# A change to a kernel

A Trainium2 kernel in Tile for eight cores. Each change is traced through the code before it is run; then its result is given, and at the end why.

## The inputs

From the reference program:

~~~python
kernel_name = 'mk_adaln_d1_jaxref_r8_f9d887'
~~~

The reference program's inputs, by name, type and shape, before any split over the cores:

~~~text
L0_attn_x: bfloat16 [4, 1024, 256]
L0_attn_Wq: bfloat16 [256, 256]
L0_attn_Wk: bfloat16 [256, 64]
L0_attn_Wv: bfloat16 [256, 64]
L0_attn_Wout: bfloat16 [256, 256]
L0_ffn_gate_w: bfloat16 [64, 256]
L0_ffn_gate_bias: bfloat16 [64]
L0_ffn_w1: bfloat16 [64, 64, 256]
L0_ffn_w2: bfloat16 [64, 256, 64]
L0_ffn_shared_up: bfloat16 [256, 256]
L0_ffn_shared_down: bfloat16 [256, 256]
L0_c: bfloat16 [4, 256]
L0_wmod: bfloat16 [256, 1536]
~~~

## The kernel

This version passes the check below.

~~~python
import numpy as np
from contextlib import ExitStack
import concourse.bass as bass
import concourse.tile as tile
from concourse import mybir
from ml_dtypes import bfloat16 as npbf16
BF = mybir.dt.bfloat16
F32 = mybir.dt.float32
ACT = mybir.ActivationFunctionType
ALU = mybir.AluOpType
def input_shard_spec():
    return {
        "L0_attn_x": (("core_a", "core_b"), None, None),
        "L0_c": (("core_a", "core_b"), None),
    }
def _consts():
    ident = np.eye(128, dtype=np.float32)
    rot = np.zeros((128, 128), np.float32)
    sel = np.zeros((128, 128), np.float32)
    e16 = np.zeros((128, 128), np.float32)
    for kh in range(4):
        o = 32 * kh
        for d in range(8):
            rot[o + d + 8, o + d] = -1.0
            rot[o + d, o + d + 8] = 1.0
        sel[o + 16, kh] = 1.0
        e16[0, o + 16] = 1.0
    frac = np.arange(0, 16, 2, dtype=np.float32) / np.float32(16)
    ts = np.float32(10000.0) ** frac
    ang = np.arange(1024, dtype=np.float32)[:, None] * (np.float32(1.0) / ts)[None, :]
    cs = np.zeros((128, 2, 1024), np.float32)
    for kh in range(4):
        for d in range(16):
            cs[32 * kh + d, 0] = np.cos(ang[:, d % 8])
            cs[32 * kh + d, 1] = np.sin(ang[:, d % 8])
        cs[32 * kh + 16, 0] = 1.0
    cs2 = np.stack([cs, np.concatenate([cs[:, :, 512:], cs[:, :, :512]], axis=2)], axis=0)
    aug = np.arange(128) % 32 == 16
    onesk = np.ones((128, 128), np.float32)
    onesk[aug, :] = 0.0
    onesk[:, aug] = 0.0
    pack = np.concatenate([ident, rot, sel, e16, onesk], axis=1).astype(npbf16)
    epsc = np.zeros((128, 7), np.float32)
    epsc[:, 0] = 1e-5
    epsc[:, 1] = 1e-6
    epsc[:, 2] = np.where(aug, 1.0, 1e-6)
    epsc[:, 3] = np.where((np.arange(128) // 32) % 2 == 0, 0.0, -30000.0)
    epsc[:, 4] = np.where((np.arange(128) // 32) % 2 == 1, 0.0, -30000.0)
    epsc[:, 5] = (np.arange(128) // 32) % 2 == 0
    epsc[:, 6] = (np.arange(128) // 32) % 2 == 1
    ex = np.zeros((128, 32, 2, 64), np.float32)
    for e in range(64):
        ex[e, e % 32, e // 32, :] = 1.0
    return ident, pack, cs2.reshape(2 * 128, 2048).astype(npbf16), epsc, ex.reshape(128, 4096).astype(npbf16)
def kernel(tc, ins, outs):
    nc = tc.nc
    P = 128
    x, c_in = ins["L0_attn_x"], ins["L0_c"]
    out = outs[0]
    ident_np, pack_np, cs_np, eps_np, ex_np = _consts()
    ident32_d = nc.inline_tensor(ident_np, name="ident32")
    pack_d = nc.inline_tensor(pack_np, name="packc")
    cs_d = nc.inline_tensor(cs_np, name="cossin")
    eps_d = nc.inline_tensor(eps_np, name="epsc")
    ex_d = nc.inline_tensor(ex_np, name="expand")
    E = mybir.EngineType
    nc.scalar.preload_act_table_set("natural_log_exp_and_others")
    pid = nc.sync.partition_id()
    half = pid % 2
    with ExitStack() as es:
        cp = es.enter_context(tc.tile_pool(name="const", bufs=1))
        wk = es.enter_context(tc.tile_pool(name="work", bufs=2))
        pp = es.enter_context(tc.tile_pool(name="probs", bufs=4))
        dr = es.enter_context(tc.tile_pool(name="dram", bufs=2, space=bass.MemoryType.DRAM))
        psS = es.enter_context(tc.psum_pool(name="psS", bufs=2))
        psA = es.enter_context(tc.psum_pool(name="psA", bufs=1))
        psH = es.enter_context(tc.psum_pool(name="psH", bufs=1))
        psY = es.enter_context(tc.psum_pool(name="psY", bufs=1))
        psM = es.enter_context(tc.psum_pool(name="psM", bufs=1))
        bank = {"a": psA, "h": psH, "y": psY, "m": psM}
        def ps(tag, shape, dt, name):
            return bank[tag].tile(shape, dt, name=name, tag=tag)
        es.enter_context(tc.manual_schedule(engines={E.PE, E.Activation, E.DVE, E.Pool, E.SP}))
        mm = nc.tensor.matmul
        cT = cp.tile([P, 2], BF, name="cT")
        with nc.allow_non_contiguous_dma(reason="tiny"):
            nc.scalar.dma_start(out=cT[:], in_=c_in[0, :].rearrange("(k p) -> p k", p=P))
        wmod = cp.tile([P, 2, 1536], BF, name="wmod")
        wmv = ins["L0_wmod"].rearrange("(k p) m -> p k m", p=P)
        nc.scalar.dma_start(out=wmod[:, :, 0:512], in_=wmv[:, :, 0:512])
        eps = cp.tile([P, 7], F32, name="eps")
        nc.scalar.dma_start(out=eps[:], in_=eps_d[:, :])
        xt = cp.tile([P, 8, 256], BF, name="xt")
        nc.sync.dma_start(out=xt[:, 0:4, :], in_=x[0, bass.ds(half * 512, 512), :].rearrange("(t p) c -> p t c", p=P))
        nc.sync.dma_start(out=xt[:, 4:8, :], in_=x[0, bass.ds((1 - half) * 512, 512), :].rearrange("(t p) c -> p t c", p=P))
        pack = cp.tile([P, 640], BF, name="pack")
        nc.sync.dma_start(out=pack[:], in_=pack_d[:, :])
        ident, rot, sel, e16, onesk = (pack[:, 128 * i : 128 * i + 128] for i in range(5))
        wkv = cp.tile([P, 2, 2, 64], BF, name="wkv")
        nc.sync.dma_start(out=wkv[:, :, 0, :], in_=ins["L0_attn_Wk"].rearrange("(k p) m -> p k m", p=P))
        wqn = cp.tile([P, 2, 256], BF, name="wqn")
        nc.sync.dma_start(out=wqn[:], in_=ins["L0_attn_Wq"].rearrange("(k p) m -> p k m", p=P))
        cs = cp.tile([P, 2, 1024], BF, name="cs")
        nc.sync.dma_start(out=cs[:].rearrange("p a b -> p (a b)"), in_=cs_d[bass.ds(half * 128, 128), :])
        nc.sync.dma_start(out=wkv[:, :, 1, :], in_=ins["L0_attn_Wv"].rearrange("(k p) m -> p k m", p=P))
        nc.sync.dma_start(out=wmod[:, :, 512:1536], in_=wmv[:, :, 512:1536])
        wo = cp.tile([P, 4, 256], BF, name="wo")
        wo_v = ins["L0_attn_Wout"].rearrange("(kh g d) c -> kh d g c", kh=4, g=4)
        ones = cp.tile([P, 512], BF, name="ones")
        nc.vector.memset(ones[:], 1.0)
        wt_ = psS.tile([P, 2, 512], F32, name="warmup", tag="s")
        def warm(n, w=None):
            for _ in range(n):
                mm(wt_[:, 0, :] if w is None else w, lhsT=ones[:, 0:128], rhs=ones[:], start=True, stop=True)
        wkp = cp.tile([P, 2, 2, 4, 32], BF, name="wkp")
        nc.vector.memset(wkp[:], 0.0)
        wq = cp.tile([P, 2, 2, 4, 4, 32], BF, name="wq")
        nc.vector.memset(wq[:], 0.0)
        nc.vector.memset(wo[:], 0.0)
        va = cp.tile([P, 8, 4, 32], BF, name="va")
        nc.gpsimd.memset(va[:], 1.0)
        for kh in range(4):
            nc.sync.dma_start(out=wo[32 * kh : 32 * kh + 16, :, :], in_=wo_v[kh])
        w2d = [dr.tile([256, 1024], BF, name=f"w2d{q}", tag=f"w2d{q}", bufs=1) for q in range(4)]
        for q in range(4):
            nc.sync.dma_start(out=w2d[q][:, :].rearrange("h (e i) -> h e i", e=16), in_=ins["L0_ffn_w2"][16 * q : 16 * q + 16].rearrange("e h i -> h e i"))
        ident32 = cp.tile([P, 128], F32, name="ident32")
        nc.sync.dma_start(out=ident32[:], in_=ident32_d[:, :])
        bias = cp.tile([P, 64], BF, name="bias")
        nc.sync.dma_start(out=bias[:], in_=ins["L0_ffn_gate_bias"][:].partition_broadcast(P))
        w1T = cp.tile([P, 2, 34 * 128], BF, name="w1T")
        w2T = cp.tile([P, 34, 256], BF, name="w2T")
        gwT = cp.tile([P, 2, 64], BF, name="gwT")
        nc.sync.dma_start_transpose(out=gwT[:], in_=ins["L0_ffn_gate_w"][:, :])
        w1f = ins["L0_ffn_w1"].rearrange("e i h -> (e i) h")
        for q in range(4):
            nc.sync.dma_start_transpose(out=w1T[:, :, q * 1024 : (q + 1) * 1024], in_=w1f[q * 1024 : (q + 1) * 1024, :])
        nc.sync.dma_start_transpose(out=w1T[:, :, 4096:4352], in_=ins["L0_ffn_shared_up"][:, :])
        nc.sync.dma_start_transpose(out=w2T[:, 32:34, :], in_=ins["L0_ffn_shared_down"][:, :])
        for q in range(4):
            nc.sync.dma_start_transpose(out=w2T[:, 8 * q : 8 * q + 8, :], in_=w2d[q][:, :])
        ex = cp.tile([P, 32, 128], BF, name="ex")
        nc.sync.dma_start(out=ex[:].rearrange("p a b -> p (a b)"), in_=ex_d[:, :])
        wkv_k = wkv[:, :, 0, :].rearrange("p k (h d) -> p k h d", h=4)
        nc.gpsimd.tensor_copy(wkp[:, :, 0, :, 0:16], wkv_k)
        nc.gpsimd.tensor_copy(wkp[:, :, 1, :, 8:16], wkv_k[:, :, :, 0:8])
        nc.gpsimd.tensor_scalar(wkp[:, :, 1, :, 0:8], wkv_k[:, :, :, 8:16], -1.0, None, op0=ALU.mult)
        sce = cp.tile([P, 2], F32, name="sce")
        nc.scalar.activation(sce[:], cT[:], ACT.Exp, scale=-1.0)
        wqv = [wqn[:, k, :].rearrange("p (h g d) -> p g h d", h=4, g=4) for k in range(2)]
        for k in range(2):
            nc.scalar.copy(wq[:, k, 0, :, :, 0:16], wqv[k])
            nc.gpsimd.tensor_copy(wq[:, k, 1, :, :, 8:16], wqv[k][:, :, :, 0:8])
            nc.gpsimd.tensor_scalar(wq[:, k, 1, :, :, 0:8], wqv[k][:, :, :, 8:16], -1.0, None, op0=ALU.mult)
        sc = cp.tile([P, 2], BF, name="sc")
        modc = cp.tile([P, 8], F32, name="modc")
        gg = cp.tile([P, 2, 256], F32, name="gg")
        wog = cp.tile([P, 4, 256], BF, name="wog")
        def modcols(lo, cols, tag):
            mps = ps(tag, [P, 4], F32, "mps")
            for j, cb_ in enumerate(cols):
                for k in range(2):
                    mm(mps[:, j : j + 1], lhsT=wmod[:, k, cb_ * 128 : cb_ * 128 + 128], rhs=sc[:, k : k + 1], start=(k == 0), stop=(k == 1))
            return lambda: (
                nc.vector.tensor_copy(modc[:, lo : lo + 2], mps[:, 0:2]),
                nc.vector.tensor_scalar(modc[:, lo + 2 : lo + 4], mps[:, 2:4], 1.0, None, op0=ALU.add),
            )
        st = cp.tile([P, 8, 6], F32, name="st")
        mv = cp.tile([P, 8, 2], F32, name="mv")
        rs = cp.tile([P, 8], F32, name="rs")
        xn = wk.tile([P, 8, 256], BF, name="xn", tag="w2r", bufs=3)
        hT = cp.tile([P, 2, 1024], BF, name="hT")
        kTh = [cp.tile([P, 1024], BF, name=f"kT{i}") for i in range(2)]
        def k_fin(i, t1, ri, lo):
            nc.vector.tensor_tensor(kTh[i][:, lo : lo + 512], t1[:, 0, :], ri[:], op=ALU.mult)
        qT = cp.tile([P, 4, 4, 128], BF, name="qT")
        def bn(t):
            nc.vector.bn_stats(st[:, t, :], xt[:, t, :])
        def ag(t):
            nc.vector.bn_aggr(mv[:, t, :], st[:, t, :])
        def rstd(hf):
            s_ = slice(hf * 4, hf * 4 + 4)
            nc.scalar.activation(rs[:, s_], mv[:, s_, 1], ACT.Ln, bias=eps[:, 0:1])
            nc.scalar.activation(rs[:, s_], rs[:, s_], ACT.Exp, scale=-0.5)
        def xnorm(u, eng):
            eng.tensor_scalar(xn[:, u, :], xt[:, u, :], mv[:, u, 0:1], rs[:, u : u + 1], op0=ALU.subtract, op1=ALU.mult)
        def transposes(hf, k, tag):
            tp = ps(tag, [P, 512], BF, "tp")
            for t in range(4):
                nc.tensor.transpose(tp[:, t * 128 : t * 128 + 128], xn[:, hf * 4 + t, k * 128 : k * 128 + 128], ident)
            return tp
        def hT_dve(hf, k, tp):
            nc.vector.tensor_scalar(hT[:, k, hf * 512 : hf * 512 + 512], tp[:], modc[:, 2 + k : 3 + k], modc[:, k : k + 1], op0=ALU.mult, op1=ALU.add)
        def hT_act(hf, k, tp):
            nc.scalar.activation(hT[:, k, hf * 512 : hf * 512 + 512], tp[:], ACT.Identity, scale=modc[:, 2 + k : 3 + k], bias=modc[:, k : k + 1])
        def kproj(hf, rt, dst):
            if rt == 0:
                mm(dst, lhsT=e16, rhs=ones[:], start=True, stop=False)
            for k in range(2):
                mm(dst, lhsT=wkp[:, k, rt, :, :].rearrange("p h d -> p (h d)"), rhs=hT[:, k, hf * 512 : hf * 512 + 512], start=(k == 0 and rt == 1), stop=(k == 1))
        def vproj(hf, tag):
            vp = ps(tag, [P, 4, 64], F32, "vp")
            for t in range(4):
                for k in range(2):
                    mm(vp[:, t, :], lhsT=hT[:, k, hf * 512 + t * 128 : hf * 512 + t * 128 + 128], rhs=wkv[:, k, 1, :], start=(k == 0), stop=(k == 1))
            return vp
        def v_evac(hf, vp):
            nc.vector.tensor_copy(va[:, hf * 4 : hf * 4 + 4, :, 0:16], vp[:].rearrange("p t (h d) -> p t h d", h=4))
        def rope_mults(nm, plain, rotd, n, w, tok0, pool_t2):
            t1 = wk.tile([P, n, w], BF, name="t1" + nm, tag="t1")
            t2 = wk.tile([P, n, w], BF, name="t2" + nm, tag="t2")
            csb = [cs[:, i, tok0 : tok0 + w].unsqueeze(1).broadcast_to([P, n, w]) for i in range(2)]
            (nc.gpsimd if pool_t2 else nc.vector).tensor_tensor(t2[:], rotd.rearrange("p (n w) -> p n w", n=n), csb[1], op=ALU.mult)
            nc.vector.tensor_tensor(t1[:], plain.rearrange("p (n w) -> p n w", n=n), csb[0], op=ALU.mult)
            return t1, t2
        def rope_sum(t1, t2, eng=None):
            (eng or nc.vector).tensor_tensor(t1[:], t1[:], t2[:], op=ALU.add)
        def sumsq(sq, n, tag, w):
            ss = ps(tag, [P, w], F32, "ss")
            for g in range(n):
                mm(ss[:], lhsT=onesk, rhs=sq[:, g * w : g * w + w], start=(g == 0), stop=(g == n - 1))
            return ss
        def rinv_ln(ss, w, dim):
            ri = wk.tile([P, w], F32, name="ri", tag=f"ri{w}", bufs=1 if w == 512 else 2)
            nc.scalar.activation(ri[:], ss[:], ACT.Ln, scale=1.0 / dim, bias=eps[:, 2:3])
            return ri
        nn = cp.tile([P, 3, 512], BF, name="nn")
        nk2 = nn[:, 0:2, :].rearrange("p a t -> p (a t)")
        nq2 = nn[:, 2, :].rearrange("p (c t) -> p c t", c=4)
        def norm2(dst, ss, ri, eng=None):
            nc.vector.tensor_tensor(dst, ss[:], ri[:], op=ALU.mult)
            (eng or nc.gpsimd).tensor_tensor(dst, dst, ri[:], op=ALU.mult)
        def rinv_exp(ri, w, off=None):
            rib = wk.tile([P, w], BF, name="rib", tag=f"rib{w}", bufs=4 if w == 128 else 2)
            nc.scalar.activation(rib[:], ri[:], ACT.Exp, scale=-0.5, bias=0.0 if off is None else eps[:, 3 + off : 4 + off])
            return rib
        s_tiles, p_tiles, av_tiles = {}, {}, {}
        def S(n, s=None):
            if n >= 64:
                return
            c, kb, hp = n // 16, (n % 16) // 2, n % 2
            if s is None:
                s = psS.tile([P, 2, 512], F32, name="s", tag="s")
            for h2 in range(2):
                o = 64 * h2
                mm(s[:, h2, :], lhsT=kTh[hp][o : o + 64, kb * 128 : kb * 128 + 128], rhs=qT[o : o + 64, c, :, :].rearrange("p g t -> p (g t)"), start=True, stop=True)
            s_tiles[n] = s
        def EXP(n):
            hp = n % 2
            if hp == 0:
                p_tiles[n // 2] = pp.tile([P, 4, 512], BF, name="pt", tag="pt")
            pt = p_tiles[n // 2]
            nc.scalar.activation(pt[:, 2 * hp : 2 * hp + 2, :], s_tiles.pop(n)[:], ACT.Exp, scale=0.25)
        def AV(kk):
            c, kb = kk // 8, kk % 8
            if kb == 0:
                av_tiles[c] = ps("a", [P, 512], F32, "av")
            av, pt = av_tiles[c], p_tiles.pop(kk)
            for kh in range(4):
                mm(av[32 * kh : 32 * kh + 32, :], lhsT=va[:, kb, kh, :], rhs=pt[:, 2 * (kh % 2) + kh // 2, :], start=(kb == 0), stop=(kb == 7), tile_position=(0, 32 * kh))
        x1s, x2bs, st_ = {}, {}, {}
        def c_avs(c):
            avs = wk.tile([P, 4, 128], BF, name="avs", tag="avs")
            nc.vector.tensor_copy(avs[:].rearrange("p g t -> p (g t)"), av_tiles.pop(c)[:])
            st_["avs"] = avs
        def c_dn(c):
            avs = st_["avs"]
            dn = ps("m", [P, 4, 4], F32, "dn")
            for g in range(4):
                mm(dn[:, g, :], lhsT=avs[:, g, :], rhs=sel[:, 0:4], start=True, stop=True)
            rec = wk.tile([P, 4, 4], F32, name="rec", tag="rec")
            nc.vector.reciprocal(rec[:], dn[:])
            recb = wk.tile([P, 4, 4, 32], BF, name="recb", tag="recb")
            nc.vector.tensor_copy(recb[:], rec[:].unsqueeze(3).broadcast_to([P, 4, 4, 32]))
            st_["recb"] = recb
        def c_db(c):
            avs, recb = st_["avs"], st_["recb"]
            db = ps("m", [P, 4, 128], F32, "db")
            for g in range(4):
                mm(db[:, g, :], lhsT=recb[:, g, :, :].rearrange("p a b -> p (a b)"), rhs=ident, start=True, stop=True)
            enc = wk.tile([P, 4, 128], BF, name="enc", tag="enc")
            nc.vector.tensor_tensor(enc[:], avs[:], db[:], op=ALU.mult)
            st_["enc"] = enc
        def c_ap(c):
            enc = st_["enc"]
            ap = ps("m", [P, 256], F32, "ap")
            for g in range(4):
                mm(ap[:], lhsT=enc[:, g, :], rhs=wog[:, g, :], start=(g == 0), stop=(g == 3))
            x1 = wk.tile([P, 256], F32, name="x1", tag="x1", bufs=3)
            nc.vector.tensor_tensor(x1[:], ap[:], xt[:, c, :], op=ALU.add)
            x1s[c] = x1
            st2 = wk.tile([P, 6], F32, name="st2", tag="st2")
            mv2 = wk.tile([P, 2], F32, name="mv2", tag="mv2")
            nc.vector.bn_stats(st2[:], x1[:])
            nc.vector.bn_aggr(mv2[:], st2[:])
            st_["mv2"] = mv2
        def c_rs(c):
            r2s = wk.tile([P, 1], F32, name="r2s", tag="r2s")
            nc.scalar.activation(r2s[:], st_["mv2"][:, 1:2], ACT.Ln, bias=eps[:, 0:1])
            nc.scalar.activation(r2s[:], r2s[:], ACT.Exp, scale=-0.5)
            st_["r2s"] = r2s
        def c_x2(c):
            x2 = wk.tile([P, 256], F32, name="x2", tag="x2", bufs=1)
            nc.vector.tensor_scalar(x2[:], x1s[c][:], st_["mv2"][:, 0:1], st_["r2s"][:], op0=ALU.subtract, op1=ALU.mult)
            st_["x2"] = x2
        def c_tp2(c):
            x2 = st_["x2"]
            if c == 3:
                tps = [ps(t_, [P, 128], F32, "tp2") for t_ in "mh"]
                tps = [t_[:] for t_ in tps]
            else:
                tp = ps("m", [P, 2, 128], F32, "tp2")
                tps = [tp[:, k, :] for k in range(2)]
            for k in range(2):
                nc.tensor.transpose(tps[k], x2[:, k * 128 : k * 128 + 128], ident32[:])
            x2f = wk.tile([P, 2, 128], F32, name="x2f", tag="x2f", bufs=1)
            x2b = wk.tile([P, 2, 128], BF, name="x2b", tag="x2b")
            for k in range(2):
                if c == 3 and k == 1:
                    nc.scalar.activation(x2f[:, k, :], tps[k], ACT.Identity, scale=modc[:, 6 + k : 7 + k], bias=modc[:, 4 + k : 5 + k])
                else:
                    nc.vector.tensor_scalar(x2f[:, k, :], tps[k], modc[:, 6 + k : 7 + k], modc[:, 4 + k : 5 + k], op0=ALU.mult, op1=ALU.add)
            if c == 3:
                nc.vector.tensor_copy(x2b[:, 0, :], x2f[:, 0, :])
                nc.scalar.copy(x2b[:, 1, :], x2f[:, 1, :])
            else:
                nc.vector.tensor_copy(x2b[:], x2f[:])
            x2bs[c] = x2b
            st_["x2f"] = x2f
        gw32 = cp.tile([P, 2, 64], F32, name="gw32")
        def c_lg(c):
            x2f = st_["x2f"]
            lg = ps("m", [P, 64], F32, "lg")
            for k in range(2):
                mm(lg[:], lhsT=x2f[:, k, :], rhs=gw32[:, k, :], start=(k == 0), stop=(k == 1))
            st_["lg"] = lg
        def c_sg(c):
            scr = wk.tile([P, 64], F32, name="scr", tag="scr")
            nc.scalar.activation(scr[:], st_["lg"][:], ACT.Exp, scale=-1.0)
            st_["scr"] = scr
        def c_r1(c):
            scr = st_["scr"]
            nc.vector.tensor_scalar(scr[:], scr[:], 1.0, None, op0=ALU.add)
            nc.vector.reciprocal(scr[:], scr[:])
            sb = wk.tile([P, 64], F32, name="sb", tag="sb")
            nc.vector.tensor_tensor(sb[:], scr[:], bias[:], op=ALU.add)
            st_["sb"] = sb
        def c_r2(c):
            sb = st_["sb"]
            t8 = wk.tile([P, 8, 8], F32, name="t8", tag="t8")
            for g in range(8):
                nc.vector.max(t8[:, g, :], sb[:, g * 8 : g * 8 + 8])
            gs = wk.tile([P, 8], F32, name="gs", tag="gs")
            nc.vector.tensor_tensor(gs[:], t8[:, :, 0], t8[:, :, 1], op=ALU.add)
            gm = wk.tile([P, 8], F32, name="gm", tag="gm")
            nc.vector.max(gm[:], gs[:])
            msk = wk.tile([P, 8], F32, name="msk", tag="msk")
            nc.vector.tensor_scalar(msk[:], gs[:], gm[:, 3:4], -1e30, op0=ALU.is_lt, op1=ALU.mult)
            st_["msk"] = msk
        def c_r3(c):
            sb, msk, scr = st_["sb"], st_["msk"], st_["scr"]
            mk = wk.tile([P, 64], F32, name="mk", tag="mk")
            nc.vector.tensor_tensor(mk[:].rearrange("p (g e) -> p g e", g=8), sb[:].rearrange("p (g e) -> p g e", g=8), msk[:].unsqueeze(2).broadcast_to([P, 8, 8]), op=ALU.add)
            m8 = wk.tile([P, 8], F32, name="m8", tag="m8")
            nc.vector.max(m8[:], mk[:])
            wd = wk.tile([P, 2, 32], BF, name="wd", tag="wd")
            sm = wk.tile([P, 1], F32, name="sm", tag="sm", bufs=3)
            nc.vector.scalar_tensor_tensor(wd[:].rearrange("p t i -> p i t"), mk[:].rearrange("p (i t) -> p i t", t=2), m8[:, 5:6], scr[:].rearrange("p (i t) -> p i t", t=2), op0=ALU.is_ge, op1=ALU.mult, accum_out=sm[:])
            st_["wd"] = wd
            sms[c] = sm
        sms = {}
        def c_sm(c):
            sm = sms[c]
            nc.vector.tensor_scalar(sm[:], sm[:], 1e-20, 0.4, op0=ALU.add, op1=ALU.mult)
            nc.vector.reciprocal(sm[:], sm[:])
        wbs = {}
        wts_all = [cp.tile([P if c == 3 else 64, 128], BF, name=f"wts{c}") for c in range(4)]
        nc.gpsimd.memset(wts_all[3][:], 0.0)
        def c_wt(c):
            wtp = ps("m", [64, 128], BF, "wtp")
            nc.tensor.transpose(wtp[:], st_["wd"][:].rearrange("p t i -> p (t i)"), ident)
            wts = wts_all[c]
            if c in (1, 2):
                nc.scalar.copy(wts[0:64, :], wtp[:])
            else:
                nc.vector.tensor_copy(wts[0:64, :], wtp[:])
            st_["wts"] = wts
            wdr = dr.tile([64, 128], BF, name="wdr", tag="wdr")
            nc.sync.dma_start(out=wdr[:], in_=wts[0:64, :])
            wb = wk.tile([P, 32, 128], BF, name="wb", tag="sqb")
            for lo, hi in ((0, 16), (16, 32)) if c < 3 else ((24, 32),):
                for t in range(2):
                    nc.sync.dma_start(
                        out=wb[64 * t : 64 * t + 64, lo:hi, :].rearrange("p i k -> p (i k)"),
                        in_=wdr[32 * t + lo : 32 * t + hi, :].rearrange("i k -> (i k)").partition_broadcast(64),
                    )
            wbs[c] = wb
        sqs, ys = {}, {}
        GR = [8, 0, 1, 2, 3, 4, 5, 6, 7]
        def mm1(c, h, j, blk):
            for k in range(2):
                mm(h[:, j, :], lhsT=w1T[:, k, blk * 128 : blk * 128 + 128], rhs=x2bs[c][:, k, :], start=(k == 0), stop=(k == 1))
        def e_up(c, i, tail=False):
            b4 = GR[i]
            nb = 4 if b4 < 8 else 2
            if tail:
                h = psS.tile([P, 4, 128], F32, name="h", tag="s")
            else:
                h = ps("h" if i % 2 == 1 or i == 8 else "y" if c == 0 else "m", [P, 4, 128], F32, "h")
            for j in range(nb):
                mm1(c, h, j, b4 * 4 + j)
            sq = wk.tile([P, 4, 128], BF, name="sq", tag="sq", bufs=14)
            if tail:
                u = wk.tile([P, 4, 128], BF, name="u", tag="u", bufs=3)
                nc.scalar.activation(u[:, 0:nb, :], h[:, 0:nb, :], ACT.Relu)
                nc.scalar.activation(sq[:, 0:nb, :], u[:, 0:nb, :], ACT.Square)
            else:
                hs_[c, i] = h
                if not on_act(c, i):
                    e_relu(c, i, sq)
            sqs[c, i] = sq
        hs_ = {}
        def on_act(c, i):
            return i % 2 == 0 and i < 8
        def e_relu(c, i, sq=None):
            nb = 4 if GR[i] < 8 else 2
            h = hs_.pop((c, i))
            sq = sqs[c, i] if sq is None else sq
            u = wk.tile([P, 4, 128], BF, name="u", tag="u", bufs=3)
            if on_act(c, i):
                nc.scalar.activation(u[:, 0:nb, :], h[:, 0:nb, :], ACT.Relu)
            else:
                nc.vector.tensor_scalar(u[:, 0:nb, :], h[:, 0:nb, :], 0.0, None, op0=ALU.max)
            (nc.vector if i % 2 == 1 else nc.gpsimd).tensor_tensor(sq[:, 0:nb, :], u[:, 0:nb, :], u[:, 0:nb, :], op=ALU.mult)
        def e_w(c, i, eng=None):
            b4 = GR[i]
            if b4 < 8:
                sq = sqs[c, i]
                (eng or nc.vector).tensor_tensor(sq[:], sq[:], wbs[c][:, b4 * 4 : b4 * 4 + 4, :], op=ALU.mult)
        def e_mm2(y, r2, j, blk, first, last):
            mm(y, lhsT=r2[:, j, :], rhs=w2T[:, blk, :], start=first, stop=last)
        gg1 = gg[:, 1, :]
        def e_down(c, i):
            b4 = GR[i]
            if i == 0:
                ys[c] = ps("y", [P, 2, 256], F32, "y")
                for j in range(2):
                    e_mm2(ys[c][:, 1, :], sqs[c, i], j, b4 * 4 + j, j == 0, j == 1)
            else:
                for j in range(4):
                    e_mm2(ys[c][:, 0, :], sqs[c, i], j, b4 * 4 + j, i == 1 and j == 0, i == 8 and j == 3)
        def e_base(c):
            t = wk.tile([P, 256], F32, name="yb", tag="yb")
            nc.vector.tensor_tensor(t[:], ys[c][:, 1, :], gg1, op=ALU.mult)
            (nc.vector if c == 3 else nc.gpsimd).tensor_tensor(t[:], t[:], x1s[c][:], op=ALU.add)
            ys[c, "b"] = t
        oall = cp.tile([P, 4, 256], BF, name="oall")
        every = [cp.tile([P, 8, 256], BF, name=f"every{c}") for c in range(4)]
        hold = {}
        def open_cc():
            hold["cc"] = es.enter_context(tc.collective(replica_groups=[list(range(8))], shared_outs=[e[:] for e in every], sems=4))
        def e_send(c):
            cc = hold["cc"]
            hold[c] = cc.remote_dma_broadcast_einops(every[c][:], oall[:, c, :], remote_sem=cc.sems[c], repeat="R p f -> S p R f")
        def e_out(c):
            yo = wk.tile([P, 256], F32, name="yo", tag="yo", bufs=1)
            nc.vector.scalar_tensor_tensor(yo[:], ys[c][:, 0, :], sms[c][:], gg1, op0=ALU.mult, op1=ALU.mult)
            nc.vector.tensor_tensor(oall[:, c, :], yo[:], ys[c, "b"][:], op=ALU.add)
            e_send(c)
        def e_store(c):
            cc = hold["cc"]
            cc.wait_inc(cc.sems[c], hold[c], acquire=[every[c][:]])
            for b in range(2):
                (nc.sync if b == 0 or c < 3 else nc.scalar).dma_start(
                    out=out[2 * b : 2 * b + 2].rearrange("b (r t p) c -> t p (b r) c", p=P, r=2)[c],
                    in_=every[c][:, 4 * b : 4 * b + 4, :],
                )
        def q_proj(c, tag):
            qp = ps(tag, [P, 4, 128], F32, "qp")
            for g in range(4):
                for k in range(2):
                    mm(qp[:, g, :], lhsT=wq[:, k, 0, g, :, :].rearrange("p h d -> p (h d)"), rhs=hT[:, k, c * 128 : c * 128 + 128], start=(k == 0), stop=(k == 1))
            raw = wk.tile([P, 512], BF, name="raw", tag="raw", bufs=3)
            nc.vector.tensor_copy(raw[:], qp[:].rearrange("p g t -> p (g t)"))
            sq = wk.tile([P, 512], BF, name="sqq", tag="sqq")
            nc.vector.tensor_tensor(sq[:], raw[:], raw[:], op=ALU.mult)
            st_["q", c] = raw, sq
        def q_ss(c, tag):
            st_["qss", c] = sumsq(st_["q", c][1], 4, tag, 128)
        def q_ri(c):
            st_["qri", c] = rinv_exp(rinv_ln(st_["qss", c], 128, 256), 128)
        def q_cs(c):
            raw = st_["q", c][0][:].rearrange("p (g t) -> p g t", g=4)
            csr = wk.tile([P, 2, 128], BF, name="csr", tag="csr")
            nc.vector.tensor_tensor(csr[:], cs[:, :, c * 128 : c * 128 + 128], st_["qri", c][:].unsqueeze(1).broadcast_to([P, 2, 128]), op=ALU.mult)
            a = wk.tile([P, 4, 128], BF, name="qa", tag="t1")
            b = wk.tile([P, 4, 128], BF, name="qb", tag="t2")
            nc.vector.tensor_tensor(b[:], raw, csr[:, 1:2, :].broadcast_to([P, 4, 128]), op=ALU.mult)
            nc.gpsimd.tensor_tensor(a[:], raw, csr[:, 0:1, :].broadcast_to([P, 4, 128]), op=ALU.mult)
            st_["qab", c] = a, b
        def q_rot(c, tag):
            a, b = st_["qab", c]
            r = ps(tag, [P, 512], F32, "rq")
            mm(r[:], lhsT=rot, rhs=b[:].rearrange("p g t -> p (g t)"), start=True, stop=True)
            nc.vector.tensor_tensor(qT[:, c, :, :].rearrange("p g t -> p (g t)"), a[:].rearrange("p g t -> p (g t)"), r[:], op=ALU.add)
        for t in range(4):
            bn(t)
        nc.vector.tensor_scalar(sce[:], sce[:], 1.0, None, op0=ALU.add)
        for t in range(4):
            ag(t)
        nc.vector.reciprocal(sce[:], sce[:])
        nc.vector.tensor_tensor(sc[:], sce[:], cT[:], op=ALU.mult)
        rstd(0)
        warm(13)
        mod0 = modcols(0, [0, 1, 2, 3], "a")
        warm(4)
        bn(4)
        mod0()
        for u in range(4):
            xnorm(u, nc.vector)
        tp0 = transposes(0, 0, "h")
        tp1 = transposes(0, 1, "m")
        bn(5)
        hT_dve(0, 0, tp0)
        hT_act(0, 1, tp1)
        for t in (6, 7):
            bn(t)
        for t in range(4, 8):
            ag(t)
        rstd(1)
        warm(4)
        kp0 = psS.tile([P, 2, 512], F32, name="kp0", tag="s")
        kproj(0, 0, kp0[:, 0, :])
        sqk = wk.tile([P, 512], BF, name="sqk", tag="sqq")
        nc.scalar.activation(sqk[:], kp0[:, 0, :], ACT.Square)
        kr0 = ps("y", [P, 512], F32, "kr0")
        kproj(0, 1, kr0[:])
        qp0 = psS.tile([P, 2, 512], F32, name="qp0", tag="s")
        qr0 = ps("a", [P, 512], F32, "qr0")
        def qproj0(rt, dst):
            for g in range(4):
                for k in range(2):
                    mm(dst[:, g * 128 : g * 128 + 128], lhsT=wq[:, k, rt, g, :, :].rearrange("p h d -> p (h d)"), rhs=hT[:, k, 0:128], start=(k == 0), stop=(k == 1))
        qproj0(0, qp0[:, 0, :])
        ssk = sumsq(sqk, 1, "h", 512)
        sqq = wk.tile([P, 512], BF, name="sqq0", tag="sqq")
        nc.scalar.activation(sqq[:], qp0[:, 0, :], ACT.Square)
        k1, k2 = rope_mults("k", kp0[:, 0, :], kr0[:], 1, 512, 0, False)
        lnk = rinv_ln(ssk, 512, 64)
        qproj0(1, qr0[:])
        ssq = sumsq(sqq, 4, "m", 128)
        rope_sum(k1, k2, nc.gpsimd)
        rika = rinv_exp(lnk, 512, 0)
        lnq = rinv_ln(ssq, 128, 256)
        riq = rinv_exp(lnq, 128)
        rikb = rinv_exp(lnk, 512, 1)
        q1, q2 = rope_mults("q", qp0[:, 0, :], qr0[:], 4, 128, 0, False)
        rope_sum(q1, q2)
        k_fin(0, k1, rika, 0)
        nc.vector.tensor_tensor(qT[:, 0, :, :], q1[:], riq[:].unsqueeze(1).broadcast_to([P, 4, 128]), op=ALU.mult)
        k_fin(1, k1, rikb, 0)
        for u in range(4, 8):
            xnorm(u, nc.gpsimd if u % 2 == 0 else nc.vector)
        vp0 = vproj(0, "y")
        w2_ = ps("a", [P, 512], F32, "warm2")
        norm2(nq2[:, 0, :], ssq, riq)
        warm(5, w2_[:])
        S(0)
        S(1)
        tp2 = transposes(1, 0, "m")
        tp3 = transposes(1, 1, "a")
        v_evac(0, vp0)
        hT_dve(1, 0, tp2)
        hT_dve(1, 1, tp3)
        norm2(nk2[:, 0:512], ssk, rika)
        fill = {}
        post, mid = {}, {}
        def at(n, *fs):
            fill.setdefault(n, []).extend(fs)
        def late(n, *fs):
            post.setdefault(n, []).extend(fs)
        K1 = {}
        def k1_plain():
            K1["p"] = ps("y", [P, 512], F32, "kp1")
            kproj(1, 0, K1["p"][:])
            K1["sq"] = wk.tile([P, 512], BF, name="sqk1", tag="sqq")
        def k1_rot():
            K1["r"] = ps("m", [P, 512], F32, "kr1")
            kproj(1, 1, K1["r"][:])
        def k1_sq():
            nc.scalar.activation(K1["sq"][:], K1["p"][:], ACT.Square)
        def k1_mult():
            K1["t"] = rope_mults("k1", K1["p"][:], K1["r"][:], 1, 512, 512, False)
            rope_sum(*K1["t"], nc.gpsimd)
        def k1_ss():
            K1["ss"] = sumsq(K1["sq"], 1, "h", 512)
        def k1_ri():
            ln = rinv_ln(K1["ss"], 512, 64)
            K1["ri"] = rinv_exp(ln, 512)
            nc.vector.tensor_tensor(nk2[:, 512:1024], K1["ss"][:], K1["ri"][:], op=ALU.mult)
        def k1_norm():
            nc.gpsimd.tensor_tensor(nk2[:, 512:1024], nk2[:, 512:1024], K1["ri"][:], op=ALU.mult)
        def k1_fin():
            t = K1["t"][0][:, 0, :]
            nc.vector.tensor_tensor(t, t, K1["ri"][:], op=ALU.mult)
            for i in range(2):
                nc.vector.tensor_scalar(kTh[i][:, 512:1024], t, eps[:, 5 + i : 6 + i], None, op0=ALU.mult)
        def v1():
            v_evac(1, vproj(1, "y"))
        late(0, k1_plain)
        at(1, k1_rot)
        at(2, k1_sq, k1_mult)
        late(2, k1_ss)
        at(3, k1_ri)
        late(3, v1)
        at(4, k1_fin, k1_norm)
        G = {}
        def mod1():
            modcols(4, [6, 7, 8, 9], "h")()
        def mod0b():
            scb = cp.tile([P, 2, 128], BF, name="scb")
            nc.vector.tensor_copy(scb[:], sc[:].unsqueeze(2).broadcast_to([P, 2, 128]))
            G["scb"] = scb
        def mod2():
            gps = ps("h", [P, 512], F32, "gps")
            for j, base in enumerate((512, 1280)):
                for k in range(2):
                    mm(gps[:, j * 256 : j * 256 + 256], lhsT=G["scb"][:, k, :], rhs=wmod[:, k, base : base + 256], start=(k == 0), stop=(k == 1))
            nc.vector.tensor_copy(gab, gps[:])
        gab = gg[:].rearrange("p a b -> p (a b)")
        def mod3a():
            gsg = wk.tile([P, 512], F32, name="gsg", tag="ri512", bufs=1)
            nc.vector.tensor_scalar(gsg[:], gab, 0.0, 2.0, op0=ALU.is_ge, op1=ALU.mult)
            nc.vector.tensor_scalar(gsg[:], gsg[:], -1.0, None, op0=ALU.add)
            G["gsg"] = gsg
        def mod3b():
            nc.vector.tensor_tensor(gab, gab, G["gsg"][:], op=ALU.mult)
        def mod3c():
            nc.vector.scalar_tensor_tensor(gab, gab, 0.25, G["gsg"][:], op0=ALU.max, op1=ALU.mult)
        unsafe = {}
        def fold_k():
            nc.vector.tensor_tensor(nn[0:1, 1, :], nn[0:1, 0, :], nn[0:1, 1, :], op=ALU.max)
        def fold_k2():
            for w in (256, 128):
                nc.vector.tensor_tensor(nn[0:1, 1, 0:w], nn[0:1, 1, 0:w], nn[0:1, 1, w : 2 * w], op=ALU.max)
        def fold_q(c):
            nc.vector.tensor_tensor(nq2[0:1, 0, :], nq2[0:1, 0, :], nq2[0:1, c, :], op=ALU.max)
        def flag():
            mx = cp.tile([P, 2], F32, name="mx")
            nc.vector.tensor_reduce(out=mx[0:1, :], in_=nn[0:1, 1:3, 0:128], axis=mybir.AxisListType.X, op=ALU.max)
            fl = cp.tile([1, 1], mybir.dt.int32, name="fl")
            nc.vector.tensor_scalar(fl[:], mx[0:1, 0:1], mx[0:1, 1:2], 102400.0, op0=ALU.mult, op1=ALU.is_gt)
            unsafe["fl"] = fl
        def guard():
            rv = nc.values_load(unsafe["fl"][0:1, 0:1], engines=GE, min_val=0, max_val=1)
            with tc.If(rv > 0):
                subtract_max()
        GE = mybir.ALL_ENGINES
        def subtract_max():
            sh, sm_ = ps("h", [P, 512], F32, "sh"), ps("m", [P, 512], F32, "sm_")
            mx = wk.tile([P, 16, 4, 2], F32, name="mxall", tag="yo", bufs=1)
            qf = qT[:].rearrange("p c g t -> p (c g t)")
            qm = wk.tile([P, 2, 128], BF, name="qm", tag="csr")
            nc.vector.memset(qm[:], 0.0)
            with tc.For_i(0, 16, 1) as cg:
                for h2 in range(2):
                    o = 64 * h2
                    nc.vector.tensor_copy(qm[o : o + 64, h2, :], qf[o : o + 64, bass.ds(cg * 128, 128)])
                for kh in range(4):
                    for i, s_ in enumerate((sh, sm_)):
                        mm(s_[:], lhsT=qm[:, kh // 2, :], rhs=kTh[kh % 2][:, 512 * i : 512 * i + 512], start=True, stop=True)
                        nc.vector.tensor_reduce(out=mx[:, bass.ds(cg, 1), kh, i : i + 1], in_=s_[:].unsqueeze(1), axis=mybir.AxisListType.X, op=ALU.max)
            nm = wk.tile([P, 16, 4, 32], BF, name="nm", tag="w2r", bufs=3)
            nc.vector.memset(nm[:], 0.0)
            nc.vector.tensor_tensor(mx[:, :, :, 0], mx[:, :, :, 0], mx[:, :, :, 1], op=ALU.max)
            nc.vector.tensor_scalar(nm[:, :, :, 16], mx[:, :, :, 0], -1.0, None, op0=ALU.mult)
            for c in range(4):
                for g in range(4):
                    mm(sh[:, g * 128 : g * 128 + 128], lhsT=nm[:, 4 * c + g, :, :].rearrange("p a b -> p (a b)"), rhs=ident, start=True, stop=True)
                nc.vector.tensor_tensor(qT[:, c, :, :].rearrange("p g t -> p (g t)"), qT[:, c, :, :].rearrange("p g t -> p (g t)"), sh[:], op=ALU.add)
            ptg = wk.tile([P, 4, 512], BF, name="ptg", tag="w2r", bufs=3)
            for kb in range(8):
                pt = p_tiles[kb] if kb >= 6 else ptg
                for kh in range(4):
                    s_ = (sh, sm_)[kh % 2]
                    o = 64 * (kh // 2)
                    mm(s_[:], lhsT=kTh[kh % 2][o : o + 64, kb * 128 : kb * 128 + 128], rhs=qT[o : o + 64, 0, :, :].rearrange("p g t -> p (g t)"), start=True, stop=True)
                    nc.scalar.activation(pt[:, 2 * (kh % 2) + kh // 2, :], s_[:], ACT.Exp, scale=0.25)
                for start, stop in [(False, True), (True, False)] if kb == 0 else [(False, False)] if kb < 6 else []:
                    for kh in range(4):
                        mm(av_tiles[0][32 * kh : 32 * kh + 32, :], lhsT=va[:, kb, kh, :], rhs=pt[:, 2 * (kh % 2) + kh // 2, :], start=start, stop=stop, tile_position=(0, 32 * kh))
            S(16, s_tiles[16])
        def mod4():
            nc.gpsimd.tensor_tensor(wog[:], wo[:], gg[:, 0:1, :].broadcast_to([P, 4, 256]), op=ALU.mult)
        W = {}
        def keep_warm(k):
            if "t" not in W:
                W["t"] = ps("y", [P, 512], F32, "warm4")
            warm(k, W["t"][:])
        for n, k in ((13, 1), (14, 1), (15, 1), (16, 1), (17, 1), (18, 1), (19, 1), (20, 1), (21, 1)):
            at(n, lambda k=k: keep_warm(k))
        for c, n, tag in ((1, 3, "m"), (2, 4, "y"), (3, 6, "h")):
            late(n, lambda c=c, tag=tag: q_proj(c, tag))
            late(n + 2, lambda c=c, tag=tag: q_ss(c, tag))
            at(n + 4, lambda c=c: q_ri(c), lambda c=c: q_cs(c), lambda c=c: norm2(nq2[:, c, :], st_["qss", c], st_["qri", c], nc.vector if c == 3 else None))
            late(n + (7 if c == 3 else 6), lambda c=c, tag=tag: q_rot(c, tag))
        at(1, mod0b)
        late(3, mod1)
        late(5, mod2)
        at(6, mod3a)
        at(5, fold_k)
        at(11, fold_k2, lambda: fold_q(1), lambda: fold_q(2), lambda: fold_q(3), flag)
        at(15, guard, mod3b, mod3c, mod4)
        at(18, lambda: nc.gpsimd.tensor_copy(gw32[:], gwT[:]))
        at(21, open_cc)
        for c in range(3):
            B = 16 * (c + 1)
            F = lambda f, c=c: (lambda: f(c))
            late(B - 1, F(c_avs))
            late(B + 0, F(c_dn))
            d = 1 if c == 0 else 0
            late(B + 1 + d, F(c_db))
            late(B + 2 + d, F(c_ap))
            at(B + 5 + d, F(c_rs), F(c_x2))
            late(B + 5 + d, F(c_tp2))
            late(B + 6 + d, F(c_lg))
            at(B + 8 + d, F(c_sg), F(c_r1))
            at(B + 9 + d, F(c_r2))
            at(B + 10 + d, F(c_r3))
            mid[B + 11 + d] = [F(c_wt)]
            at(B + 13 + d, F(c_sm))
            for i in range(9 if c < 2 else 6):
                n = B + 8 + i
                at(n, lambda c=c, i=i: e_up(c, i))
                if on_act(c, i):
                    at(n + 1, lambda c=c, i=i: e_relu(c, i))
            if c < 2:
                for i in range(9):
                    n = B + 16 + i
                    at(n - (i % 2 == 0), lambda c=c, i=i: e_w(c, i, nc.gpsimd if i % 2 == 0 else None))
                    at(n + 1, lambda c=c, i=i: e_down(c, i))
                at(B + 26, F(e_base))
                at(B + 27, F(e_out))
        at(55, lambda: e_store(0))
        for n in range(64):
            EXP(n)
            for f in fill.get(n, []):
                f()
            S(n + 2)
            for f in mid.get(n, []):
                f()
            if n % 4 == 3:
                AV((n - 3) // 2)
                AV((n - 1) // 2)
            for f in post.get(n, []):
                f()
        us = []
        pair = {}
        def wexp(wts, b4, dst):
            for j in range(4):
                mm(dst[:, j, :], lhsT=ex[:, b4 * 4 + j, :], rhs=wts[:], start=True, stop=True)
            return dst
        def up(b8):
            nb = 8 if b8 < 4 else 2
            h = psS.tile([P, 8, 128], F32, name="hs", tag="s")
            for j in range(nb):
                mm1(3, h, j, b8 * 8 + j)
            if len(us) % 2 == 0:
                pair["t"] = wk.tile([P, 2, 8, 128], BF, name="ut", tag="w2r", bufs=3)
            u = pair["t"][:, len(us) % 2, 0:nb, :]
            nc.scalar.activation(u, h[:, 0:nb, :], ACT.Relu)
            us.append(u)
        c_avs(3)
        wa_ = ps("a", [P, 512], F32, "warm3")
        e_up(2, 6, True)
        e_up(2, 7, True)
        c_dn(3)
        e_up(2, 8, True)
        e_down(2, 0)
        e_w(2, 1)
        e_w(2, 2, nc.gpsimd)
        c_db(3)
        e_w(2, 4, nc.gpsimd)
        e_w(2, 3)
        e_down(2, 1)
        e_down(2, 2)
        c_ap(3)
        e_w(2, 6, nc.gpsimd)
        c_rs(3)
        e_w(2, 5)
        e_down(2, 3)
        e_down(2, 4)
        e_down(2, 5)
        c_x2(3)
        e_w(2, 7)
        c_tp2(3)
        e_down(2, 6)
        e_w(2, 8)
        e_down(2, 7)
        c_lg(3)
        c_sg(3)
        up(4)
        c_r1(3)
        e_down(2, 8)
        e_store(1)
        yo2 = wk.tile([P, 256], F32, name="yo2", tag="yo", bufs=1)
        nc.scalar.activation(yo2[:], ys[2][:, 0, :], ACT.Identity, scale=sms[2][:])
        yb2 = wk.tile([P, 256], F32, name="yb2", tag="yb")
        nc.scalar.copy(yb2[:], ys[2][:, 1, :])
        nc.gpsimd.tensor_tensor(yo2[:], yo2[:], yb2[:], op=ALU.add)
        nc.gpsimd.tensor_tensor(yo2[:], yo2[:], gg1, op=ALU.mult)
        nc.gpsimd.tensor_tensor(oall[:, 2, :], yo2[:], x1s[2][:], op=ALU.add)
        e_send(2)
        nc.gpsimd.tensor_tensor(us[0], us[0], us[0], op=ALU.mult)
        up(0)
        up(1)
        c_r2(3)
        up(2)
        c_r3(3)
        nc.vector.tensor_tensor(us[1], us[1], us[1], op=ALU.mult)
        c_wt(3)
        up(3)
        nc.gpsimd.tensor_tensor(us[3], us[3], us[3], op=ALU.mult)
        nc.vector.tensor_tensor(us[2], us[2], us[2], op=ALU.mult)
        e_store(2)
        wts3 = st_["wts"]
        pend = {}
        def wnew(b4):
            pend[b4] = wexp(wts3, b4, ps("hma"[b4 % 3], [P, 4, 128], F32, "wbp"))
        def wmul(b4):
            wbp = pend.pop(b4) if b4 < 6 else wbs[3][:, 4 * b4 : 4 * b4 + 4, :]
            r2 = us[1 + b4 // 2][:, (b4 % 2) * 4 : (b4 % 2) * 4 + 4, :]
            if b4 == 4:
                wsb = wk.tile([P, 4, 128], BF, name="wsb", tag="wsb")
                nc.scalar.copy(wsb[:], wbp[:])
                wbp = wsb
            nc.vector.tensor_tensor(r2, r2, wbp if b4 > 5 else wbp[:], op=ALU.mult)
        def down(b4):
            r2 = us[1 + b4 // 2][:, (b4 % 2) * 4 : (b4 % 2) * 4 + 4, :]
            for j in range(4):
                e_mm2(yt[:, 0, :], r2, j, b4 * 4 + j, b4 == 0 and j == 0, b4 == 7 and j == 3)
        yt = ps("y", [P, 2, 256], F32, "y")
        ysh = psS.tile([P, 2, 256], F32, name="ysh", tag="s")
        ys[3] = ysh
        wnew(0)
        wnew(1)
        for j in range(2):
            e_mm2(ysh[:, 1, :], us[0], j, 32 + j, j == 0, j == 1)
        nc.scalar.activation(us[4], us[4], ACT.Square)
        wmul(0)
        wnew(2)
        wmul(1)
        for b4 in range(8):
            if b4 + 3 < 6:
                wnew(b4 + 3)
            down(b4)
            if b4 + 2 < 8:
                wmul(b4 + 2)
            if b4 == 5:
                c_sm(3)
                e_base(3)
                ys[3] = yt
        e_out(3)
        e_store(3)
~~~

## The check

Each version is built for the chip and then run in the instruction-level simulator with its race detector on. The run must end, and the outputs must be finite and agree with the reference within bounds. A version can fail by a data race, a semaphore race, a deadlock, NaN or inf, wrong values, a read of memory that it has not written, or a refusal by the build. The simulator fills memory that was never written with NaN and refuses most reads of bytes that still belong to an earlier tile. Tile gives a tile its slot at its first write; tiles of one tag take their slots in the order in which the code first writes them, while other ready work may be reordered; a deadlock over slots is found when the kernel is built. The race detector takes semaphore waits and drains, with what follows from them, as order. Queue order serves between TensorE's matmuls and transposes, except in the row-tile case below; on another engine it does not order a compute instruction's write after an earlier compute instruction's read, whatever the distance. It also counts as data races, when nothing orders them, two engines on one PSUM bank and 32-partition quadrant, reads included; two matmuls from different row tiles of one tiling mode into one bank and quadrant; and two Pool instructions in which different Q7 cores both read or both write the same 16 partitions, the cores being counted from each operand's start partition. A wait on an engine's compute instruction covers its earlier compute instructions. Most reads of SBUF or PSUM bytes last written under another tensor's name are refused, padding included.

## Change 1, to the kernel above

~~~diff
--- before.py
+++ after.py
@@ -700,7 +700,7 @@
         for n, k in ((13, 1), (14, 1), (15, 1), (16, 1), (17, 1), (18, 1), (19, 1), (20, 1), (21, 1)):
             at(n, lambda k=k: keep_warm(k))
         for c, n, tag in ((1, 3, "m"), (2, 4, "y"), (3, 6, "h")):
-            late(n, lambda c=c, tag=tag: q_proj(c, tag))
+            late(n, lambda c=c, tag=tag: q_proj(c, "m" if c == 3 else tag))
             late(n + 2, lambda c=c, tag=tag: q_ss(c, tag))
             at(n + 4, lambda c=c: q_ri(c), lambda c=c: q_cs(c), lambda c=c: norm2(nq2[:, c, :], st_["qss", c], st_["qri", c], nc.vector if c == 3 else None))
             late(n + (7 if c == 3 else 6), lambda c=c, tag=tag: q_rot(c, tag))
@@ -708,7 +708,7 @@
         late(3, mod1)
         late(5, mod2)
         at(6, mod3a)
-        at(5, fold_k)
+        at(7, fold_k)
         at(11, fold_k2, lambda: fold_q(1), lambda: fold_q(2), lambda: fold_q(3), flag)
         at(15, guard, mod3b, mod3c, mod4)
         at(18, lambda: nc.gpsimd.tensor_copy(gw32[:], gwT[:]))
@@ -720,7 +720,7 @@
             late(B + 0, F(c_dn))
             d = 1 if c == 0 else 0
             late(B + 1 + d, F(c_db))
-            late(B + 2 + d, F(c_ap))
+            late(B + 2 + 2 * d, F(c_ap))
             at(B + 5 + d, F(c_rs), F(c_x2))
             late(B + 5 + d, F(c_tp2))
             late(B + 6 + d, F(c_lg))
~~~

### Trace

1. The diff, hunk by hunk.
 - Hunk 1: in the c = 3 chain only, `q_proj` takes its PSUM tile `qp` [P, 4, 128] F32 from tag "m" (pool `psM`, bufs=1) and no longer from "h". `q_ss(3)` and `q_rot(3)` stay on "h".
 - Hunk 2: `fold_k` moves from `at(5)` to `at(7)`. It works on row 0 of `nn`.
 - Hunk 3: `c_ap` moves from `late(B + 2 + d)` to `late(B + 2 + 2 * d)`. Only c = 0 has d = 1, so n goes from 19 to 20. It touches `ap` in "m", `x1`, `st2` and `mv2`.

2. Users of "m" around n = 6, in code order, each iteration running EXP, fill, S(n+2), mid, AV, post:
 - n=1 fill: `k1_rot` writes kr1; `k1_mult` at n=2 reads it.
 - n=3 post: `q_proj(1)` writes qp(1), and its own `tensor_copy(raw...)` reads it.
 - n=5 post: `q_ss(1)` writes ss(1).
 - n=6 post: new, `q_proj(3)` writes qp(3).
 - n=7 fill: `q_ri(1)` reads ss(1) through `nc.scalar.activation(ri[:], ss[:], ACT.Ln, ...)`; then `q_cs(1)`; then `norm2` reads ss(1) through `nc.vector.tensor_tensor(dst, ss[:], ri[:], op=ALU.mult)`.
 - n=9 post: `q_rot(1)`.
 So qp(3) asks for the only slot of "m" while ss(1) still has two reads to come in code order.

3. Does the new tile merely wait, or does the wait close on itself? The first matmul of qp(3) needs the release of ss(1), which depends on all its accessors, the last of them Ln on ScalarE and `norm2` on VectorE, both from n=7. On ScalarE, Ln follows EXP(7). EXP(7) needs S(7), issued at n=5, ahead of `q_proj(3)` on TensorE. That half can proceed, so PE waiting for Ln alone is no cycle.

4. The VectorE half. `q_proj(3)` itself emits, at n=6, `nc.vector.tensor_copy(raw[:], qp[:]...)` and then the square of `raw`. These precede the n=7 fill on VectorE. The kernel enters `tc.manual_schedule(engines={E.PE, E.Activation, E.DVE, E.Pool, E.SP})`, which puts VectorE among the engines whose order is the written one. The Trainium skill's PSUM page also says the VectorE queue is strict FIFO. The chain:
 - `norm2` for c = 1 stands behind `tensor_copy(raw)` for c = 3 on VectorE;
 - that copy waits for the matmuls of qp(3);
 - those matmuls wait for the slot of ss(1);
 - that slot waits for `norm2` of c = 1.
 The cycle is closed.

5. Could ready work be moved past it? By data alone `norm2(1)` does not depend on qp(3), so a free scheduler could hoist it before the copy. The manual schedule names DVE and PE, so no such hoist is offered for these instructions. Could another buffer absorb it? `psM` is opened with bufs=1 and `ps` passes no override, so there is no second slot. The old placement avoided the problem: on "h", `mod2`'s gps at n=5 is copied out in the same function before qp(3) at n=6.

6. Other "m" windows, for the same pattern: `c_lg` of c = 1 at n=38 is read by `c_sg` at n=40, and `e_up(1, 0)` in that same fill follows `c_sg`. For c = 0, `e_up` takes "y", so `lg` written at n=23 is read at n=25 with no "m" tile between. Only the new qp(3) falls between a write and its reads.

7. Hunk 2. `fold_k` reads `nn[0:1, 0, :]` (`norm2(nk2[:, 0:512]...)` before the loop) and `nn[0:1, 1, :]` (`k1_ri` at n=3, `k1_norm` on Pool at n=4). At n=7 both are written; `fold_k2` at n=11 still follows. Different engines get semaphores from Tile. This closes.

8. Hunk 3. For c = 0, `c_db` at n=18 leaves `st_["enc"]`; `c_ap` at n=20 uses it; `c_rs` and `c_x2` run at n=22 and need `mv2` and `x1s[0]`, set at n=20. In "m", `db` is read by the `enc` multiply at n=18, and the next tile, `tp2`, comes at n=22 post. `wog` comes from `mod4` at n=15. This closes too.

9. Forecast: hunks 2 and 3 are sound. Hunk 1 puts a slot wait on TensorE whose release lies behind VectorE's own consumer of the waiting tile. It holds for every timing, and a deadlock over slots is found when the kernel is built, so nothing else is reached first.

Verdict before the run: it deadlocks (chance of passing: 5 in 100).

### Result

The version deadlocked.

~~~text
concourse.bass_interp.DeadlockException: Deadlock detected!
Tile qp_528 (needed by I-529, InstMatmult from kernel.py::482) is waiting for a slot of tag 'm' of pool 'psM' (bufs=1); all of that tag's slots are held by ss_504.
If the tiles on a line above must be live at the same time, raise bufs= for their tag or give some of them another tag.
Core 0, ins I-530, InstMatmult from kernel.py::482 deadlocked waiting for instruction I-529, InstMatmult from kernel.py::482 to start in instruction I-530
Core 0, ins I-531, InstMatmult from kernel.py::482 deadlocked waiting for instruction I-530, InstMatmult from kernel.py::482 to start in instruction I-531
Core 0, ins I-535, InstMatmult from kernel.py::482 deadlocked waiting for instruction I-530, InstMatmult from kernels/tile_own_f
~~~

## Trying a fix

Steps 2 to 4 found it: the waiting `qp_528` is qp(3), the holder `ss_504` is ss(1), and `I-529` and `I-530` are qp(3)'s first matmuls at line 482. The repair keeps "m" but issues `q_proj(3)` after both n=7 reads of ss(1), before `q_rot(1)` at n=9.

~~~diff
--- before.py
+++ after.py
@@ -701,5 +701,5 @@
             at(n, lambda k=k: keep_warm(k))
         for c, n, tag in ((1, 3, "m"), (2, 4, "y"), (3, 6, "h")):
-            late(n, lambda c=c, tag=tag: q_proj(c, "m" if c == 3 else tag))
+            late(n + (c == 3), lambda c=c, tag=tag: q_proj(c, "m" if c == 3 else tag))
             late(n + 2, lambda c=c, tag=tag: q_ss(c, tag))
             at(n + 4, lambda c=c: q_ri(c), lambda c=c: q_cs(c), lambda c=c: norm2(nq2[:, c, :], st_["qss", c], st_["qri", c], nc.vector if c == 3 else None))
~~~

At n=7 the post list follows the fill, so Ln and the first `norm2` multiply on ss(1) precede the raw copy of qp(3). The slot is free again before `q_rot(1)` at n=9, and `q_ss(3)` at n=8 still follows its input. `raw` has three buffers, and the `sqq` slot reused was last read at n=5. Hunks 2 and 3 looked sound but ran behind this fault, so a small risk remains there. Chance of passing: 94 in 100.

The patched version passed the check.

The run confirms that issuing `q_proj(3)` at n=7 closes the fault, in the simulator, as the patched version was not run on a chip. The tag "m" and both other hunks stay. What is given up is one iteration between `q_proj(3)` and `q_ss(3)` at n=8. A second buffer for "m" is not open: `psS` fills four banks and the four other pools one each.

## Why change 1 failed

The rule: with one slot per tag, no use of the held tile may have to wait, through data or through its place in an in-order queue, for the next tile's first write. Here the `norm2` read of ss(1) stood behind the raw copy of qp(3) on VectorE. It comes from the code's order under `manual_schedule` and from the build's slot message. Before the change, `mod2` copied `gps` out of "h" in the post list of n=5, before qp(3) took that slot.

The build stops while the instructions are being ordered, so no program exists and nothing reaches a chip.

The trace in hindsight. The forecast was right. Step 4 decided it, on step 2's list of "m" tiles.

Step 8 is false where it says "the next tile, `tp2`, comes at n=22 post": the next "m" tile after `db` (n=18) is `ap` at n=20, read by the `x1` add there, then `tp2` at n=22. Its conclusion stands.

The patched version keeps the moved `fold_k` and `c_ap` and passes, so in the simulator the conclusions of steps 7 and 8 hold in that combination.

To carry over. When a tile is moved to another tag with bufs=1 under a manual schedule, list that tag's tiles in written order and check that every read of the earlier tile, on each engine, is written before the new tile's own reader on that engine. Then check that no remaining use of the earlier tile depends, over any engines, on work queued behind the new tile's first write.
